# A change to a kernel

A Trainium2 kernel in raw Bass. Each change is traced through the code before it is run; then its result is given, and at the end why.

## The inputs

The reference program's inputs, by name, type and shape:

~~~text
L0_attn_x: float32 [16, 512, 128]
L0_attn_Wq: float32 [128, 128]
L0_attn_bq: float32 [128]
L0_attn_Wk: float32 [128, 128]
L0_attn_bk: float32 [128]
L0_attn_Wv: float32 [128, 128]
L0_attn_bv: float32 [128]
L0_attn_Wo: float32 [128, 128]
L0_attn_norm_w: float32 [8]
L0_ffn_in_proj_w: float32 [384, 128]
L0_ffn_in_proj_b: float32 [384]
L0_ffn_out_proj_w: float32 [128, 128]
L0_ffn_out_proj_b: float32 [128]
L0_ffn_ln1_g: float32 [128]
L0_ffn_ln1_b: float32 [128]
L0_ffn_ln2_g: float32 [128]
L0_ffn_ln2_b: float32 [128]
L0_ffn_wg: float32 [128, 8]
L0_ffn_w1: float32 [8, 128, 512]
L0_ffn_b1: float32 [8, 512]
L0_ffn_w2: float32 [8, 512, 128]
L0_ffn_b2: float32 [8, 128]
~~~

## The kernel

This version passes the check below. Parts that the changes do not touch are left out, as marked.

~~~python
from contextlib import ExitStack
import numpy as np
import concourse.bass as bass
from concourse import mybir
ALU = mybir.AluOpType
ACT = mybir.ActivationFunctionType
F32 = mybir.dt.float32
U32 = mybir.dt.uint32
BF16 = mybir.dt.bfloat16
AX = mybir.AxisListType.X
P = 128
D = 128
LB, NS = 16, 512
# ... lines 14 to 21 left out
E, FF = 8, 512
CAP = LB * NS // E
# ... lines 24 to 26 left out
class Batch:
    def __init__(self, i, off):
        self.i, self.off = i, off
    def next(self, n=1):
        return Batch(self.i, self.off + n)
    def prev(self):
        return Batch(self.i, self.off - 1)
    @property
    def number(self):
        return self.i * 2 + self.off
    @property
    def parity(self):
        return self.off % 2
class Signal:
    def __init__(self, sem, per):
        self.sem, self.per = sem, per
    def by(self, b, n=None):
# ... lines 44 to 59 left out
def packs(sb, t):
    parts, loads = {}, []
    for pack, rows in PACKS.items():
        size = sum(int(np.prod(shape)) for _, shape in rows)
        whole = sb("pack_" + pack, [P, size])
        src = t["pack_" + pack]
        loads.append((whole[:], src.rearrange("(a n) -> a n", a=1).broadcast_to([P, size]) if pack == "wide" else src))
        at = 0
        for name, shape in rows:
            n = int(np.prod(shape))
            view = whole[:, at:at + n]
            if len(shape) == 2:
                view = view.rearrange("p (a b) -> p a b", a=shape[0])
            if len(shape) == 3:
                view = view.rearrange("p (a b c) -> p a b c", a=shape[0], b=shape[1])
            parts[name] = view
            at += n
    return parts, loads
def build(nc, t):
    t = dict(t)
    for name, shape in (("disp", (E * CAP, D)), ("ye", (E * CAP, D)), ("park", (LB, NS, D))):
        t[name] = nc.dram_tensor(name + "_scratch", shape, F32, kind="Internal").ap()
    ctx = ExitStack()
    with ctx:
        def sb(name, shape, dt=F32):
            return ctx.enter_context(nc.sbuf_tensor(name, shape, dt))
        def sem(name):
            return ctx.enter_context(nc.semaphore(name))
        bank = [ctx.enter_context(nc.psum_tensor(f"bank{i}", [P, 512], F32)) for i in range(8)]
        loaded, loads = packs(sb, t)
        ident = loaded["ident"]
        wqkvT = loaded["wqkvT"]
        woT = loaded["woT"]
        ipT = loaded["ipT"]
        opT = loaded["opT"]
        mc = sb("mc", [P, E, 2, D])
        wg = loaded["wg"]
        bqkv = loaded["bqkv"]
        bcol = loaded["bcol"]
        pbcol = sb("pbcol", [P, 1])
        ln = loaded["ln"]
        nw = loaded["norm_w"]
        trig = loaded["trig"]
        b1T = loaded["b1T"]
        rope = sb("rope", [P, 2, TT, DA])
        featw = loaded["featw"]
        jmask = loaded["jmask"]
        blockmask = loaded["blockmask"]
        upper = sb("upper", [P, P], BF16)
        ones = sb("ones", [P, P], BF16)
        first = loaded["first"]
        mhalf = sb("mhalf", [P, TT])
        lneps = sb("lneps", [P, TT])
        b2m = sb("b2m", [TT * E, D + TT])
        eps = sb("eps", [P, 1])
        carry = sb("carry", [P, E])
        everything, lasting = locals(), ctx
        ctx = early = ExitStack()
        with early:
            everything["sb"] = lambda name, shape, dt=F32: early.enter_context(nc.sbuf_tensor(name, shape, dt))
            everything["sem"] = lambda name: lasting.enter_context(nc.semaphore(name))
            soft = softmax_attention(nc, t, bank, everything)
            prep = preparation(nc, t, bank, everything)
        everything["sb"] = lambda name, shape, dt=F32: lasting.enter_context(nc.sbuf_tensor(name, shape, dt))
        squared = squared_attention_and_experts(nc, t, bank, everything)
        program(nc, lasting.enter_context(nc.Block()), prep, soft, squared)
def program(nc, block, prep, soft, squared):
    GATED, SCATTERED, EXPERTS, FINALS = squared.GATED, squared.SCATTERED, squared.EXPERTS, squared.FINALS
    b0 = Batch(0, 0)
    turns = [Batch(0, o) for o in range(NB)]
    s13, s14, s15 = (Batch(0, o) for o in range(NB - 3, NB))
    @block.tensor
    def _(pe):
        prep.first_in(pe)
        soft.zeros_in(pe)
        prep.pe_column()
        soft.pe_step(Batch(0, -3))
        soft.pe_step(Batch(0, -2))
# ... lines 138 to 148 stand in the diff
        squared.pe_xT(b0)
        soft.scores(s15)
        soft.v_bank_free(pe)
        squared.pe_qkv(b0, 0)
        soft.values(s14)
        soft.s_bank_free(pe)
        squared.pe_qkv(b0, 1)
        squared.pe_qkv(b0, 2)
        soft.output(s14)
        squared.pe_qkv(b0, 3)
        soft.pe_step(s15)
        prep.tables_in(pe)
        squared.pe_turn_q(b0)
        squared.pe_turn_k(b0)
        squared.scores_zeroed(pe)
        squared.pe_scores(b0, 0, 0)
        squared.pe_scores(b0, 0, 1)
        squared.pe_state(b0, 0)
        squared.pe_scores(b0, 1, 0)
        soft.banks_free(pe)
        for b in turns:
            squared.pe_body(b)
    @block.sync
    def _(sp):
        soft.load(Batch(0, 0))
        soft.load(Batch(0, 1))
# ... lines 175 to 185 stand in the diff
        for o in range(NB - 6, NB):
            soft.store(Batch(0, o))
        soft.all_stored()
        squared.load_tokens(0)
        for b in turns:
            squared.sp_body(b)
        squared.sp_tail()
        squared.all_stored()
    @block.scalar
    def _(act):
        prep.act_loads()
        act.preload_act_table_set("natural_log_exp_and_others")
        prep.first_in(act)
        soft.zeros_in(act)
        for o in range(-3, NB - 3):
            soft.act_step(Batch(0, o))
        squared.zeros_in(act)
        soft.act_step(s13)
        squared.act_xT(b0)
        soft.act_step(s14)
        squared.act_square_qk(b0)
        soft.copy_o(s15)
        squared.act_rsqrt(b0)
        soft.norm1(s14)
        soft.norm1(s15)
        squared.act_double(b0)
        squared.act_qT(b0)
        squared.act_kT(b0)
        squared.act_vm(b0, 0)
        squared.act_vm(b0, 2)
        soft.front_free(act)
        squared.act_square(b0, 0, 0)
        squared.act_square(b0, 0, 1)
        squared.act_square(b0, 1, 0)
        soft.memory_free(act)
        for b in turns:
            squared.act_body(b)
    @block.gpsimd
    def _(pool):
        zero = pool.to_reg(0.0)
        prep.pool_fill()
        soft.pool_zero()
        soft.zeros_in(pool)
        soft.pool_step(Batch(0, -3))
        soft.pool_step(Batch(0, -2))
        squared.pool_zero()
        soft.pool_step(Batch(0, -1))
        prep.rest_in(pool)
        for o in range(NB - 3):
            soft.pool_step(Batch(0, o))
        squared.pool_rstd(b0)
        soft.pool_step(s13)
        soft.pool_step(s14)
        soft.norm_scale1(s14)
        squared.pool_newton(b0)
        soft.norm_scale1(s15)
        prep.tables_in(pool)
        squared.pool_xxn(b0)
        squared.pool_res(b0)
        squared.pool_rstd(Batch(0, 1))
        soft.front_free(pool)
        squared.pool_mask(b0, 0, 0, zero)
        squared.pool_mask(b0, 0, 1, zero)
        soft.memory_free(pool)
        prep.disp_cleared(pool)
        for b in turns:
            squared.pool_body(b, zero)
        squared.pool_tail()
    @block.vector
    def _(dve):
        soft.zeros_in(dve)
        prep.first_in(dve)
        soft.dve_step(Batch(0, -3))
        prep.dve_column()
        soft.dve_step(Batch(0, -2))
        soft.dve_step(Batch(0, -1))
# ... lines 262 to 271 stand in the diff
        soft.dve_step(s14)
        for c in range(TT):
            squared.dve_qkv(b0, c)
        soft.dve_step(s15)
        squared.dve_ms(b0)
        squared.dve_zero_scores()
        prep.tables_in(dve)
        soft.norm_stats1(s15)
        soft.gain(s14, dve)
        squared.dve_qn(b0)
        soft.shift(s14, dve)
        squared.dve_swap(b0)
        squared.dve_cos(b0)
        soft.gain(s15, dve)
        soft.shift(s15, dve)
        squared.dve_rope(b0)
        squared.dve_qm(b0)
        squared.dve_stats(Batch(0, 1))
        soft.front_free(dve)
        squared.dve_fq(b0, 1)
        squared.dve_fk(b0, 0)
        squared.dve_xn(Batch(0, 1))
        squared.dve_fk(b0, 1)
        soft.memory_free(dve)
        for b in turns:
            squared.dve_body(b)
        squared.dve_tail()
def preparation(nc, t, bank, m):
    ident, opT, mc, rope, nw, b2m, trig, b1T = (m[k] for k in ("ident", "opT", "mc", "rope", "nw", "b2m", "trig", "b1T"))
    sp, pe, act, pool, dve = nc.sync, nc.tensor, nc.scalar, nc.gpsimd, nc.vector
    FC = FF // P
    sb, sem = m["sb"], m["sem"]
    w1T = sb("w1T", [P, E, FC, D])
# ... lines 305 to 311 stand in the diff
    rest += [(m["upper"][:], t["c_upper"]), (b2m[:], t["b2m"])]
    def act_loads():
# ... lines 314 to 329 stand in the diff
        eng.wait_ge(rest_loaded, 16 * len(rest))
    def pool_fill():
        nc.gpsimd.memset(zeros[:], 0.0).then_inc(zeros_set, 1)
        nc.gpsimd.memset(m["mhalf"][:], -0.5)
        nc.gpsimd.memset(m["lneps"][:], LN_EPS)
        nc.gpsimd.memset(m["ones"][:], 1.0)
        nc.gpsimd.memset(m["eps"][:], RMS_EPS)
        nc.gpsimd.memset(m["carry"][:], 0.0)
    def pe_column():
        nc.tensor.matmul(B_PB[:, 0:1], opT[:], m["bcol"][:, 2:3], start=True, stop=True).then_inc(pb_full, 1)
    def dve_column():
        dve.wait_ge(pb_full, 1)
# ... lines 342 to 349 stand in the diff
            nc.tensor.matmul(B_M[:, D:2 * D], b1T[:, e, c:c + 1].broadcast_to([P, P]), w2[:, e, c, :], start=(c == 0), stop=False)
        nc.tensor.matmul(B_M[:, D:2 * D], ident[0:TT * E, e:e + 1].broadcast_to([TT * E, P]), b2m[:, 0:D],
                         start=False, stop=True).then_inc(m_full, 1)
    def expert_read(eng, e):
        eng.wait_ge(m_read, e + 1)
    def dve_expert(e):
        dve.wait_ge(m_full, e + 1)
        nc.vector.tensor_copy(mc[:, e].rearrange("p a d -> p (a d)"), B_M[:, 0:2 * D]).then_inc(m_read, 1)
    def dve_tables():
        for c in range(TT):
            nc.vector.tensor_tensor(rope[:, 0, c, :], trig[:, 0, c, :], nw[:], ALU.mult).then_inc(rope_ready, 1)
            for h in range(2):
                nc.vector.tensor_tensor(rope[:, 1, c, h::2], trig[:, 1, c, h::2], nw[:, 1 - h::2], ALU.mult).then_inc(rope_ready, 1)
    def tables_in(eng):
        eng.wait_ge(rope_ready, 3 * TT)
# ... lines 365 to 371 stand in the diff
    phase.rest_in = rest_in
    phase.pool_fill = pool_fill
    phase.pe_column = pe_column
    phase.dve_column = dve_column
    phase.pe_expert = pe_expert
    phase.expert_read = expert_read
    phase.dve_expert = dve_expert
    phase.dve_tables = dve_tables
    phase.tables_in = tables_in
    return phase
def softmax_attention(nc, t, bank, m):
    ident, ipT, opT, bcol, pbcol, ln, mhalf, lneps, blockmask = (
        m[k] for k in ("ident", "ipT", "opT", "bcol", "pbcol", "ln", "mhalf", "lneps", "blockmask"))
    x, y1_dram = t["x"], t["y1"]
    sb, sem = m["sb"], m["sem"]
    sp, pe, act, pool, dve = nc.sync, nc.tensor, nc.scalar, nc.gpsimd, nc.vector
    def sig(name, per=1):
        return Signal(sem(name), per)
    two = range(2)
    xs = [sb(f"xs{i}", [P, TT, D]) for i in two]
    stats = sb("stats", [P, TT, 6])
    mv = sb("mv", [P, TT, 2])
    rstd = sb("rstd", [P, TT])
    mr = sb("mr", [P, TT])
    nb = sb("nb", [P, TT])
    xn = sb("xn", [P, TT, D])
    xT = [sb(f"xT{i}", [P, TT * P]) for i in two]
    xb = [sb(f"xb{i}", [P, TT * P]) for i in two]
    qT = sb("qT", [P, TT * P])
    kTm = sb("kTm", [P, HB, TT * P])
    v = [sb(f"v{i}", [P, TT, D]) for i in two]
    sc = sb("sc", [P, TT * HB, 32])
    mx = sb("mx", [P, TT * HB])
    ex = sb("ex", [P, TT * HB, 32])
    sm = sb("sm", [P, TT * HB])
    rs = sb("rs", [P, TT * HB])
    pr = sb("pr", [P, TT * HB, 32])
    pT = sb("pT", [P, TT * HB, P])
    oT = sb("oT", [P, TT * P])
    stats1 = sb("stats1", [P, TT, 6])
    mv1 = sb("mv1", [P, TT, 2])
    rstd1 = sb("rstd1", [P, TT])
    mr1 = sb("mr1", [P, TT])
    nb1 = sb("nb1", [P, TT])
    none = sb("none", [P, TT])
    yn = sb("yn", [P, TT, D])
    yg = sb("yg", [P, TT, D])
    y1 = [sb(f"y1_{i}", [P, TT, D]) for i in two]
    x_loaded = [Signal(sem(f"a_x_loaded{i}"), 0) for i in two]
    stored = [Signal(sem(f"a_y1_stored{i}"), 0) for i in two]
    zeroed = sig("a_zeroed")
    alone = sem("a_alone")
    s = {n: sig("a_" + n, per) for n, per in dict(
        stats=TT, mv=TT, veps=1, rstd=1, mr=1, nb=1, xn=TT, xT_full=1, xT=1, xb=1, q_full=1, q=1, k_full=1, k=HB, v_full=1, v=1,
        sc_full=1, sc=1, mx=1, sub=1, ex=1, sm=1, rs=1, pr=1, pT=TT, o_full=1, o=1, y_full=1,
        stats1=TT, mv1=TT, veps1=1, rstd1=1, mr1=1, nb1=1, yn=TT, yg=1, y1=1).items()}
    xv = x.rearrange("l (g n t) d -> g n l (t d)", t=TT, n=8)
    yv = y1_dram.rearrange("l (g n t) d -> g n l (t d)", t=TT, n=8)
    B_XT, B_Q, B_K, B_V, B_S, B_O, B_Y = *bank[0:6], bank[6:8]
    def there(b):
        return not isinstance(b.i, int) or 0 <= b.number < NB
    def load(b):
        if not (isinstance(b.i, int) and b.number < 2):
            sp.wait_ge(s["xn"].sem, s["xn"].by(b.next(-2)))
        sp.dma_start(xs[b.parity][:].rearrange("p t d -> p (t d)"), xv[b.number]).then_inc(x_loaded[b.parity].sem, 16)
    def store(b):
        sp.wait_ge(s["y1"].sem, s["y1"].by(b))
        sp.dma_start(yv[b.number], y1[b.parity][:].rearrange("p t d -> p (t d)")).then_inc(stored[b.parity].sem, 16)
    def all_stored():
        for o in two:
            sp.wait_ge(stored[o].sem, 16 * (NB // 2) + 1)
    def turn_x(b):
        pe.wait_ge(s["xn"].sem, s["xn"].by(b))
        pe.wait_ge(s["xT"].sem, s["xT"].by(b.prev()))
        for c in range(TT):
            last = nc.tensor.transpose(B_XT[:, c * P:(c + 1) * P], xn[:, c, :], ident[:])
        last.then_inc(s["xT_full"].sem, 1)
    def project_qk(b):
        pe.wait_ge(s["xT"].sem, s["xT"].by(b))
        pe.wait_ge(s["q"].sem, s["q"].by(b.prev()))
        nc.tensor.matmul(B_Q[:], ipT[:, 0:D], xT[b.parity][:], start=True, stop=True).then_inc(s["q_full"].sem, 1)
        pe.wait_ge(s["k"].sem, s["k"].by(b.prev()))
        nc.tensor.matmul(B_K[:], ipT[:, D:2 * D], xT[b.parity][:], start=True, stop=True).then_inc(s["k_full"].sem, 1)
    def project_v(b):
        pe.wait_ge(s["v"].sem, s["v"].by(b.prev()))
        for c in range(TT):
            last = nc.tensor.matmul(B_V[:, c * D:(c + 1) * D], xT[b.parity][:, c * P:(c + 1) * P],
                                    ipT[:, 2 * D:3 * D], start=True, stop=True)
        last.then_inc(s["v_full"].sem, 1)
    def scores(b):
        pe.wait_ge(s["q"].sem, s["q"].by(b))
        pe.wait_ge(s["k"].sem, s["k"].by(b))
        pe.wait_ge(s["sc"].sem, s["sc"].by(b.prev()))
        for c in range(TT):
            for k in range(4):
                a = c * P + 32 * k
                last = nc.tensor.matmul(B_S[32 * k:32 * k + 32, c * P:(c + 1) * P], qT[:, a:a + 32],
                                        kTm[:, :, a:a + 32], start=True, stop=True)
        last.then_inc(s["sc_full"].sem, 1)
    def values(b):
        pe.wait_ge(s["v"].sem, s["v"].by(b))
        pe.wait_ge(s["pT"].sem, s["pT"].by(b))
        pe.wait_ge(s["o"].sem, s["o"].by(b.prev()))
        for c in range(TT):
            for h in range(HB):
                last = nc.tensor.matmul(B_O[32 * h:32 * h + 32, c * P:(c + 1) * P], v[b.parity][:, c, 32 * h:32 * h + 32],
                                        pT[:, c * HB + h, :], start=True, stop=True)
        last.then_inc(s["o_full"].sem, 1)
    def output(b):
        pe.wait_ge(s["o"].sem, s["o"].by(b))
        pe.wait_ge(s["xb"].sem, s["xb"].by(b))
        pe.wait_ge(s["yn"].sem, s["yn"].by(b.next(-2)))
        for c in range(TT):
            nc.tensor.matmul(B_Y[b.parity][:, c * D:(c + 1) * D], oT[:, c * P:(c + 1) * P], opT[:], start=True, stop=False)
# ... lines 486 to 498 stand in the diff
            project_v(b.next(2))
        if there(b):
            output(b)
    def copy_xT(b):
        act.wait_ge(s["xT_full"].sem, s["xT_full"].by(b))
        act.wait_ge(s["v_full"].sem, s["v_full"].by(b.next(-2)))
        act.wait_ge(s["xb"].sem, s["xb"].by(b.next(-2)))
        nc.scalar.activation(xT[b.parity][:], B_XT[:], ACT.Copy).then_inc(s["xT"].sem, 1)
    def copy_qk(b):
        act.wait_ge(s["q_full"].sem, s["q_full"].by(b))
        act.wait_ge(s["sc_full"].sem, s["sc_full"].by(b.prev()))
        nc.scalar.activation(qT[:], B_Q[:], ACT.Identity, bias=bcol[:, 0:1]).then_inc(s["q"].sem, 1)
        act.wait_ge(s["k_full"].sem, s["k_full"].by(b))
        for h in range(HB):
            r = slice(32 * h, 32 * h + 32)
            nc.scalar.activation(kTm[r, h, :], B_K[r, :], ACT.Identity, bias=bcol[r, 1:2]).then_inc(s["k"].sem, 1)
    def copy_v(b):
        act.wait_ge(s["v_full"].sem, s["v_full"].by(b))
        act.wait_ge(s["o_full"].sem, s["o_full"].by(b.next(-2)))
        nc.scalar.activation(v[b.parity][:].rearrange("p t d -> p (t d)"), B_V[:], ACT.Copy).then_inc(s["v"].sem, 1)
    def exps(b):
        act.wait_ge(s["sub"].sem, s["sub"].by(b))
        act.wait_ge(s["pr"].sem, s["pr"].by(b.prev()))
        nc.scalar.activation(ex[:].rearrange("p a k -> p (a k)"), sc[:].rearrange("p a k -> p (a k)"), ACT.Exp).then_inc(s["ex"].sem, 1)
    def copy_o(b):
        act.wait_ge(s["o_full"].sem, s["o_full"].by(b))
        act.wait_ge(s["y_full"].sem, s["y_full"].by(b.prev()))
        nc.scalar.activation(oT[:], B_O[:], ACT.Copy).then_inc(s["o"].sem, 1)
    def norm(b):
        act.wait_ge(s["nb"].sem, s["nb"].by(b))
        act.wait_ge(s["xT_full"].sem, s["xT_full"].by(b.prev()))
        for c in range(TT):
            nc.scalar.activation(xn[:, c, :], xs[b.parity][:, c, :], ACT.Identity, bias=nb[:, c:c + 1],
                                 scale=rstd[:, c:c + 1]).then_inc(s["xn"].sem, 1)
    def norm1(b):
        act.wait_ge(s["nb1"].sem, s["nb1"].by(b))
        act.wait_ge(s["yg"].sem, s["yg"].by(b.prev()))
        for c in range(TT):
            nc.scalar.activation(yn[:, c, :], B_Y[b.parity][:, c * D:(c + 1) * D], ACT.Identity, bias=nb1[:, c:c + 1],
                                 scale=rstd1[:, c:c + 1]).then_inc(s["yn"].sem, 1)
    def act_step(b):
        if there(b.next(2)):
            copy_xT(b.next(2))
        if there(b.next()):
            copy_v(b.next())
        if there(b.next(2)):
            copy_qk(b.next(2))
        if there(b.next()):
            exps(b.next())
        if there(b):
            copy_o(b)
        if there(b.next(3)):
            norm(b.next(3))
        if there(b.prev()):
            norm1(b.prev())
    def norm_scale(b):
        pool.wait_ge(s["mv"].sem, s["mv"].by(b))
        pool.wait_ge(s["xn"].sem, s["xn"].by(b.prev()))
        nc.gpsimd.tensor_tensor(rstd[:], mv[:, :, 1], lneps[:], ALU.add).then_inc(s["veps"].sem, 1)
        pool.wait_ge(s["veps"].sem, s["veps"].by(b))
        nc.gpsimd.tensor_tensor(rstd[:], rstd[:], mhalf[:], ALU.pow).then_inc(s["rstd"].sem, 1)
        pool.wait_ge(s["rstd"].sem, s["rstd"].by(b))
        nc.gpsimd.tensor_tensor(mr[:], mv[:, :, 0], rstd[:], ALU.mult).then_inc(s["mr"].sem, 1)
        pool.wait_ge(s["mr"].sem, s["mr"].by(b))
        nc.gpsimd.tensor_tensor(nb[:], none[:], mr[:], ALU.subtract).then_inc(s["nb"].sem, 1)
    def norm_scale1(b):
        pool.wait_ge(s["mv1"].sem, s["mv1"].by(b))
        pool.wait_ge(s["yn"].sem, s["yn"].by(b.prev()))
        nc.gpsimd.tensor_tensor(rstd1[:], mv1[:, :, 1], lneps[:], ALU.add).then_inc(s["veps1"].sem, 1)
        pool.wait_ge(s["veps1"].sem, s["veps1"].by(b))
        nc.gpsimd.tensor_tensor(rstd1[:], rstd1[:], mhalf[:], ALU.pow).then_inc(s["rstd1"].sem, 1)
        pool.wait_ge(s["rstd1"].sem, s["rstd1"].by(b))
        nc.gpsimd.tensor_tensor(mr1[:], mv1[:, :, 0], rstd1[:], ALU.mult).then_inc(s["mr1"].sem, 1)
        pool.wait_ge(s["mr1"].sem, s["mr1"].by(b))
        nc.gpsimd.tensor_tensor(nb1[:], none[:], mr1[:], ALU.subtract).then_inc(s["nb1"].sem, 1)
    def probs(b):
        pool.wait_ge(s["rs"].sem, s["rs"].by(b))
        pool.wait_ge(s["pT"].sem, s["pT"].by(b.prev()))
        nc.gpsimd.tensor_tensor(pr[:], ex[:], rs[:].unsqueeze(2).broadcast_to([P, TT * HB, 32]), ALU.mult).then_inc(s["pr"].sem, 1)
    def gain(b, eng):
        eng.wait_ge(s["yn"].sem, s["yn"].by(b))
        eng.wait_ge(s["y1"].sem, s["y1"].by(b.prev()))
        eng.tensor_tensor(yg[:], yn[:], ln[:, 0, :].unsqueeze(1).broadcast_to([P, TT, D]), ALU.mult).then_inc(s["yg"].sem, 1)
    def shift(b, eng):
        eng.wait_ge(s["yg"].sem, s["yg"].by(b))
        done = b.i * 16 + 16 * (b.off // 2)
        if not isinstance(b.i, int) or done > 0:
            eng.wait_ge(stored[b.parity].sem, done + 1)
        eng.tensor_tensor(y1[b.parity][:], yg[:], ln[:, 1, :].unsqueeze(1).broadcast_to([P, TT, D]), ALU.add).then_inc(s["y1"].sem, 1)
    def pool_step(b):
        if there(b.next(3)):
            norm_scale(b.next(3))
        if there(b.prev()):
            norm_scale1(b.prev())
        if there(b.next()):
            probs(b.next())
        if there(b.prev()):
            gain(b.prev(), pool)
            shift(b.prev(), pool)
    def pool_zero():
        nc.gpsimd.memset(none[:], 0.0)
        nc.gpsimd.memset(kTm[:], 0.0)
        nc.gpsimd.memset(pT[:], 0.0).then_inc(zeroed.sem, 1)
    def zeros_in(eng):
        eng.wait_ge(zeroed.sem, zeroed.by(Batch(0, 0)))
    def norm_stats(b):
        dve.wait_ge(x_loaded[b.parity].sem, b.i * 16 + 16 * (b.off // 2 + 1))
        dve.wait_ge(s["mr"].sem, s["mr"].by(b.prev()))
        for c in range(TT):
            nc.vector.bn_stats(stats[:, c, :], xs[b.parity][:, c, :]).then_inc(s["stats"].sem, 1)
        dve.wait_ge(s["stats"].sem, s["stats"].by(b))
        dve.sem_inc(alone, 1)
        for c in range(TT):
            nc.vector.bn_aggr(mv[:, c, :], stats[:, c, :]).then_inc(s["mv"].sem, 1)
    def copy_xb(b):
        dve.wait_ge(s["xT"].sem, s["xT"].by(b))
        dve.wait_ge(s["y_full"].sem, s["y_full"].by(b.next(-2)))
        nc.vector.tensor_scalar(xb[b.parity][:], xT[b.parity][:], pbcol[:], None, ALU.add).then_inc(s["xb"].sem, 1)
    def norm_stats1(b):
        dve.wait_ge(s["y_full"].sem, s["y_full"].by(b))
        dve.wait_ge(s["mr1"].sem, s["mr1"].by(b.prev()))
        for c in range(TT):
            nc.vector.bn_stats(stats1[:, c, :], B_Y[b.parity][:, c * D:(c + 1) * D]).then_inc(s["stats1"].sem, 1)
        dve.wait_ge(s["stats1"].sem, s["stats1"].by(b))
        dve.sem_inc(alone, 1)
        for c in range(TT):
            nc.vector.bn_aggr(mv1[:, c, :], stats1[:, c, :]).then_inc(s["mv1"].sem, 1)
    def softmax_top(b):
        dve.wait_ge(s["sc_full"].sem, s["sc_full"].by(b))
        dve.wait_ge(s["ex"].sem, s["ex"].by(b.prev()))
        nc.vector.scalar_tensor_tensor(out=sc[:], in0=B_S[:].rearrange("p (a k) -> p a k", k=32), scalar=float(DB) ** -0.5,
                                       in1=blockmask[:].unsqueeze(1).broadcast_to([P, TT * HB, 32]),
                                       op0=ALU.mult, op1=ALU.add).then_inc(s["sc"].sem, 1)
        dve.wait_ge(s["sc"].sem, s["sc"].by(b))
        nc.vector.tensor_reduce(mx[:], sc[:], AX, ALU.max).then_inc(s["mx"].sem, 1)
        dve.wait_ge(s["mx"].sem, s["mx"].by(b))
        nc.vector.tensor_tensor(sc[:], sc[:], mx[:].unsqueeze(2).broadcast_to([P, TT * HB, 32]), ALU.subtract).then_inc(s["sub"].sem, 1)
    def softmax_sum(b):
        dve.wait_ge(s["ex"].sem, s["ex"].by(b))
        nc.vector.tensor_reduce(sm[:], ex[:], AX, ALU.add).then_inc(s["sm"].sem, 1)
        dve.wait_ge(s["sm"].sem, s["sm"].by(b))
        dve.wait_ge(s["pr"].sem, s["pr"].by(b.prev()))
        nc.vector.reciprocal(rs[:], sm[:]).then_inc(s["rs"].sem, 1)
    def turn_probs(b):
        dve.wait_ge(s["pr"].sem, s["pr"].by(b))
        dve.wait_ge(s["o_full"].sem, s["o_full"].by(b.prev()))
        for k in range(4):
            r = slice(32 * k, 32 * k + 32)
            nc.vector.transpose(pT[r, :, r], pr[r, :, :]).then_inc(s["pT"].sem, 1)
# ... lines 648 to 661 stand in the diff
            softmax_sum(b.next())
    def k_bank_free(eng):
        eng.wait_ge(s["k"].sem, s["k"].by(Batch(0, NB - 1)))
    def q_bank_free(eng):
        eng.wait_ge(s["q"].sem, s["q"].by(Batch(0, NB - 1)))
    def v_bank_free(eng):
        eng.wait_ge(s["v"].sem, s["v"].by(Batch(0, NB - 1)))
    def s_bank_free(eng):
        eng.wait_ge(s["sc"].sem, s["sc"].by(Batch(0, NB - 1)))
    def front_free(eng):
        eng.wait_ge(s["y_full"].sem, s["y_full"].by(Batch(0, NB - 1)))
    def banks_free(eng):
        eng.wait_ge(s["yn"].sem, s["yn"].by(Batch(0, NB - 1)))
    def memory_free(eng):
        eng.wait_ge(s["y1"].sem, s["y1"].by(Batch(0, NB - 1)))
        for o in two:
            eng.wait_ge(stored[o].sem, 16 * (NB // 2) + 1)
    phase = Phase()
    phase.signals = [*s.values(), zeroed, *stored]
    phase.load = load
    phase.store = store
    phase.all_stored = all_stored
    phase.pe_step = pe_step
    phase.act_step = act_step
    phase.pool_step = pool_step
    phase.dve_step = dve_step
    phase.pool_zero = pool_zero
    phase.zeros_in = zeros_in
    phase.banks_free = banks_free
    phase.k_bank_free = k_bank_free
    phase.q_bank_free = q_bank_free
    phase.v_bank_free = v_bank_free
    phase.s_bank_free = s_bank_free
    phase.front_free = front_free
    phase.scores = scores
    phase.values = values
    phase.output = output
    phase.norm_stats1 = norm_stats1
    phase.norm_scale1 = norm_scale1
    phase.copy_o = copy_o
    phase.norm1 = norm1
    phase.gain = gain
    phase.shift = shift
    phase.memory_free = memory_free
    return phase
class Ring:
    def __init__(self, banks, passed, released):
        self.banks, self.passed, self.released, self.order = banks, passed, released, {}
    def take(self, pe, name, b):
        k = len(self.order)
        assert (name, b.number) not in self.order
        self.order[name, b.number] = k
        if k >= len(self.banks):
            prior, of = list(self.order)[k - len(self.banks)]
            signal, n = self.released[prior]
            pe.wait_ge(signal.sem, signal.by(Batch(0, of), n))
        return self.banks[k % len(self.banks)]
    def at(self, eng, name, b):
        k = self.order[name, b.number]
        eng.wait_ge(self.passed, k + 1)
        return self.banks[k % len(self.banks)]
def squared_attention_and_experts(nc, t, bank, m):
    ident, wqkvT, woT, mc, wg, bqkv, ln, rope, featw, jmask = (
        m[k] for k in ("ident", "wqkvT", "woT", "mc", "wg", "bqkv", "ln", "rope", "featw", "jmask"))
    upper, ones, first, mhalf, lneps, eps, carry = (m[k] for k in ("upper", "ones", "first", "mhalf", "lneps", "eps", "carry"))
    x, y1_dram, out, disp, ye, park = t["x"], t["y1"], t["out"], t["disp"], t["ye"], t["park"]
    H2 = 2 * HA
    W = OFF * DA
    sb, sem = m["sb"], m["sem"]
    sp, pe, act, pool, dve = nc.sync, nc.tensor, nc.scalar, nc.gpsimd, nc.vector
    two = range(2)
    GB = 4
    GC = GB * TT
    NE = E * CAP // 512
# ... lines 736 to 800 left out
    f = {n: Signal(sem("f_" + n), per) for n, per in dict(
        y1T=1, lg=1, gate=len(GATE), ge=1, sums=len(SUMS), slots=len(SLOTS), takenT=1, made=1,
        acc=TT, stats2=TT, mv2=TT, veps2=1, rstd2=1, z=TT, zg=1, outs=1).items()}
    released = {"xT": (s["xT"], 1), "q": (s["qT"], 1), "k": (s["kT"], 1), "out": (s["zo"], 1),
                "y1T": (f["y1T"], 1), "lg": (f["lg"], 1), "rank": (f["slots"], 2), "takenT": (f["takenT"], 1), "made": (f["made"], 1)}
# ... lines 806 to 812 left out
    slots_in = disp.rearrange("(k p r) d -> k p r d", p=P, r=TT)
# ... lines 814 to 816 left out
    def load_x(b):
        if b.number >= 2:
            sp.wait_ge(s["res"].sem, s["res"].by(b.prev().prev()))
        sp.dma_start(xs[b.parity][:], xv[b.number]).then_inc(x_loaded[b.parity], 16)
    def store_park(b):
        sp.wait_ge(s["zo"].sem, s["zo"].by(b))
        sp.dma_start(pv[b.number], zo[b.parity][:]).then_inc(parked_out[b.parity], 16)
    def load_tokens(j):
        if j >= 2:
            sp.wait_ge(scattered[j % 2], 16 * GC * (j // 2))
        for l in range(GB * j, GB * j + GB):
            sp.dma_start(token[l % RING][:], yv[l]).then_inc(token_loaded[j % 2], 16)
    def all_scattered():
        for i in two:
            sp.wait_ge(scattered[i], 16 * GC * (NB // RING))
    def load_taken(k):
        if k >= 3:
            sp.wait_ge(f["takenT"].sem, f["takenT"].by(numbered(k - 3)))
        sp.dma_start(taken[k % 3][:], slots_in[k]).then_inc(taken_loaded[k % 3], 16)
    def store_made(k):
        sp.wait_ge(f["made"].sem, f["made"].by(numbered(k)))
        sp.dma_start(slots_out[k], made[k % 2][:]).then_inc(made_out[k % 2], 16)
# ... lines 839 to 841 left out
    def load_final(l):
        if l >= 2:
            sp.wait_ge(f["acc"].sem, f["acc"].by(numbered(l - 2)))
            sp.wait_ge(f["outs"].sem, f["outs"].by(numbered(l - 2)))
        sp.dma_start(y1[l % 2][:], yv[l]).then_inc(y1_loaded[l % 2], 16)
        if l not in TAIL:
            sp.wait_ge(parked_out[l % 2], 16 * (l // 2 + 1))
            sp.dma_start(parked[l % 2][:], pv[l]).then_inc(park_loaded[l % 2], 16)
    def store_out(l):
        sp.wait_ge(f["outs"].sem, f["outs"].by(numbered(l)))
        sp.dma_start(ov[l], outs[l % 2][:]).then_inc(stored[l % 2], 16)
    def sp_body(b):
# ... lines 854 to 870 left out
        if turn in FINALS:
            one, other = FINALS[turn]
            if one == 0:
                all_made(sp)
# ... lines 875 to 883 left out
    def all_stored():
        for o in two:
            sp.wait_ge(stored[o], 16 * (NB // 2))
    def pe_xT(b):
        pe.wait_ge(s["xn"].sem, s["xn"].by(b))
        to = ring.take(pe, "xT", b)
# ... lines 890 to 894 left out
        to = ring.take(pe, f"qkv{c}", b)
# ... lines 896 to 962 left out
        to = ring.take(pe, "out", b)
# ... lines 964 to 969 left out
        to = ring.take(pe, "y1T", numbered(l))
# ... lines 971 to 975 left out
        to = ring.take(pe, "lg", numbered(l))
# ... lines 977 to 981 left out
        to = ring.take(pe, "rank", numbered(j))
# ... lines 983 to 990 left out
        to = ring.take(pe, "takenT", numbered(k))
# ... lines 992 to 994 left out
    def pe_made(k):
        pe.wait_ge(f["takenT"].sem, f["takenT"].by(numbered(k)))
        to = ring.take(pe, "made", numbered(k))
        src = takenT[k % 2][:].rearrange("p c d -> p (c d)")
        for c in range(TT):
            last = nc.tensor.matmul(to[:, c * D:(c + 1) * D], src[:, c * P:(c + 1) * P], mc[:, k * 512 // CAP, 0, :], start=True, stop=True)
# ... lines 1001 to 1106 left out
        to = qd[:].rearrange("p c h d -> p (c h) d")
# ... lines 1108 to 1248 left out
    def pool_res(b):
        pool.wait_ge(s["xxn"].sem, s["xxn"].by(b))
        nc.gpsimd.tensor_tensor(res[b.parity][:], res[b.parity][:], ln[:, 3, :].unsqueeze(1).broadcast_to([P, TT, D]),
                                ALU.add).then_inc(s["res"].sem, 1)
    def pool_scatter(q):
# ... lines 1254 to 1256 left out
        pool.wait_ge(f["slots"].sem, f["slots"].by(numbered(l // GB), SLOTS.index("to_slot") + 1))
        nc.gpsimd.indirect_dma_start(out=disp, out_offset=bass.IndirectOffsetOnAxis(ap=to_slot[:, q:q + 1], axis=0),
                                     in_=token[l % RING][:, c, :], in_offset=None, bounds_check=E * CAP - 1,
                                     oob_is_err=False).then_inc(scattered[j % 2], 16)
    def pool_gather(l, c):
# ... lines 1262 to 1264 left out
        nc.gpsimd.indirect_dma_start(out=got[l % 2][:, c, :], out_offset=None, in_=ye,
                                     in_offset=bass.IndirectOffsetOnAxis(ap=from_slot[:, q:q + 1], axis=0), bounds_check=E * CAP - 1,
# ... lines 1267 to 1274 left out
    def pool_gain(l):
# ... lines 1276 to 1278 left out
        nc.gpsimd.tensor_tensor(zg[:], z[:], ln[:, 2, :].unsqueeze(1).broadcast_to([P, TT, D]), ALU.mult).then_inc(f["zg"].sem, 1)
    def pool_body(b, zero):
# ... lines 1281 to 1287 left out
        if turn:
            pool_mask(b, 0, 0, zero)
            if one is not None:
                if one == 0:
                    pool.wait_ge(f["slots"].sem, f["slots"].by(numbered(NB // GB - 1), SLOTS.index("from_slot") + 1))
# ... lines 1293 to 1375 left out
    def dve_qn(b):
        dve.wait_ge(s["rr"].sem, s["rr"].by(b))
        dve.wait_ge(s["qr"].sem, s["qr"].by(b.prev()))
        nc.vector.tensor_tensor(qn[:], qkv[b.parity][:, :, 0:2 * D].rearrange("p c (h d) -> p c h d", d=DA),
                                rr[:].unsqueeze(3).broadcast_to([P, TT, H2, DA]), ALU.mult).then_inc(s["qn"].sem, 1)
    def dve_swap(b):
        dve.wait_ge(s["qn"].sem, s["qn"].by(b))
        for e in two:
            nc.vector.tensor_tensor(t2[:, :, :, e::2], qn[:, :, :, 1 - e::2],
                                    rope[:, 1, :, e::2].unsqueeze(2).broadcast_to([P, TT, H2, DA // 2]), ALU.mult).then_inc(s["t2"].sem, 1)
    def dve_cos(b):
        dve.wait_ge(s["ms"].sem, s["ms"].by(b))
        nc.vector.tensor_tensor(t1[:], qn[:], rope[:, 0].unsqueeze(2).broadcast_to([P, TT, H2, DA]), ALU.mult).then_inc(s["t1"].sem, 1)
# ... lines 1389 to 1441 left out
    def dve_gate(j):
# ... lines 1443 to 1448 left out
        nc.vector.tensor_tensor(sh[:], lg[:], top[:].unsqueeze(2).broadcast_to([P, GC, E]), ALU.subtract).then_inc(f["gate"].sem, 1)
        dve.wait_ge(f["gate"].sem, f["gate"].by(b, GATE.index("sh") + 1))
        nc.vector.scalar_tensor_tensor(out=pick[:], in0=sh[:], scalar=0.0, in1=first[:].unsqueeze(1).broadcast_to([P, GC, E]),
# ... lines 1452 to 1455 left out
        nc.vector.tensor_tensor(oh[:], pick[:], best[:].unsqueeze(2).broadcast_to([P, GC, E]), ALU.is_equal).then_inc(f["gate"].sem, 1)
# ... lines 1457 to 1467 left out
    def dve_slots(j):
# ... lines 1469 to 1471 left out
        nc.vector.tensor_tensor(loc[:], src[:, 0:GC * E].rearrange("p (c e) -> p c e", c=GC),
                                carry[:].unsqueeze(1).broadcast_to([P, GC, E]), ALU.add).then_inc(f["slots"].sem, 1)
        dve.wait_ge(f["slots"].sem, f["slots"].by(b, SLOTS.index("loc") + 1))
        nc.vector.tensor_tensor(carry[:], src[:, GC * E:(GC + 1) * E], carry[:], ALU.add).then_inc(f["slots"].sem, 1)
        nc.vector.tensor_tensor(pick[:], loc[:], oh[:], ALU.mult).then_inc(f["slots"].sem, 1)
        dve.wait_ge(f["slots"].sem, f["slots"].by(b, SLOTS.index("lo") + 1))
        nc.vector.tensor_reduce(ls[:], pick[:], AX, ALU.add).then_inc(f["slots"].sem, 1)
        dve.wait_ge(f["slots"].sem, f["slots"].by(b, SLOTS.index("ls") + 1))
        nc.vector.tensor_scalar(kp[:], ls[:], float(CAP), None, ALU.is_lt).then_inc(f["slots"].sem, 1)
        nc.vector.scalar_tensor_tensor(out=s0[:], in0=best[:], scalar=-float(CAP), in1=ls[:], op0=ALU.mult, op1=ALU.add).then_inc(f["slots"].sem, 1)
        dve.wait_ge(f["slots"].sem, f["slots"].by(b, SLOTS.index("kp") + 1))
        dve.wait_ge(f["slots"].sem, f["slots"].by(b, SLOTS.index("s0") + 1))
        dve.wait_ge(f["sums"].sem, f["sums"].by(b, SUMS.index("gr") + 1))
        nc.vector.tensor_tensor(w[:, mine], kp[:], gr[:], ALU.mult).then_inc(f["slots"].sem, 1)
        nc.vector.scalar_tensor_tensor(out=s1[:], in0=kp[:], scalar=-float(E * CAP), in1=s0[:], op0=ALU.mult, op1=ALU.add).then_inc(f["slots"].sem, 1)
        nc.vector.tensor_scalar(s2[:], s0[:], float(E * CAP), float(E * CAP - 1), ALU.add, ALU.min).then_inc(f["slots"].sem, 1)
        dve.wait_ge(f["slots"].sem, f["slots"].by(b, SLOTS.index("s1") + 1))
        dve.wait_ge(f["slots"].sem, f["slots"].by(b, SLOTS.index("s2") + 1))
        nc.vector.tensor_scalar(to_slot[:, mine], s1[:], float(2 * E * CAP), None, ALU.add).then_inc(f["slots"].sem, 1)
        nc.vector.tensor_copy(from_slot[:, mine], s2[:]).then_inc(f["slots"].sem, 1)
    def dve_made(k):
# ... lines 1493 to 1495 left out
        nc.vector.tensor_tensor(made[k % 2][:], src[:].rearrange("p (c d) -> p c d", c=TT),
                                mc[:, k * 512 // CAP, 1, :].unsqueeze(1).broadcast_to([P, TT, D]), ALU.add).then_inc(f["made"].sem, 1)
# ... lines 1498 to 1613 left out
    phase = Phase()
    phase.signals = [*s.values(), *f.values(), zeroed]
    phase.GATED, phase.SCATTERED, phase.EXPERTS, phase.FINALS = GATED, SCATTERED, EXPERTS, FINALS
    phase.load_x, phase.load_tokens, phase.sp_body, phase.sp_tail, phase.all_stored = load_x, load_tokens, sp_body, sp_tail, all_stored
    phase.pe_xT, phase.pe_qkv, phase.pe_turn_q, phase.pe_turn_k = pe_xT, pe_qkv, pe_turn_q, pe_turn_k
    phase.pe_scores, phase.pe_state, phase.pe_body = pe_scores, pe_state, pe_body
    phase.act_xT, phase.act_square_qk, phase.act_rsqrt, phase.act_double = act_xT, act_square_qk, act_rsqrt, act_double
    phase.act_qT, phase.act_kT, phase.act_vm, phase.act_square, phase.act_body = act_qT, act_kT, act_vm, act_square, act_body
    phase.pool_rstd, phase.pool_newton, phase.pool_xxn, phase.pool_res = pool_rstd, pool_newton, pool_xxn, pool_res
    phase.pool_mask, phase.pool_body, phase.pool_tail, phase.pool_zero = pool_mask, pool_body, pool_tail, pool_zero
    phase.zeros_in, phase.scores_zeroed, phase.dve_zero_scores = zeros_in, scores_zeroed, dve_zero_scores
    phase.dve_stats, phase.dve_xn, phase.dve_qkv, phase.dve_ms, phase.dve_qn = dve_stats, dve_xn, dve_qkv, dve_ms, dve_qn
    phase.dve_swap, phase.dve_cos, phase.dve_rope, phase.dve_qm = dve_swap, dve_cos, dve_rope, dve_qm
    phase.dve_fq, phase.dve_fk, phase.dve_body, phase.dve_tail = dve_fq, dve_fk, dve_body, dve_tail
    return phase
def constants():
# ... lines 1630 to 1640 left out
    return {
# ... lines 1642 to 1648 left out
        "first": np.broadcast_to(E - np.arange(E), (P, E)).astype(np.float32).copy(),
# ... lines 1650 to 1653 left out
def laid_out(inputs):
    g = {n.split("_", 1)[1]: np.asarray(inputs["L0_" + n]) for n in _INS}
    fc = FF // P
    arrays = {
        "x": g["x"], "b2m": np.concatenate([np.tile(g["b2"], (TT, 1)), np.arange(TT * E)[:, None] // E == np.arange(TT)[None, :]], 1),
        "w1T": g["w1"].reshape(E, D, fc, P).transpose(3, 0, 2, 1), "w2": g["w2"].reshape(E, fc, P, D).transpose(2, 0, 1, 3),
# ... lines 1660 to 1689 left out
~~~

## The check

Each version is built for the chip and then run in the instruction-level simulator with its race detector on. The run must end, and the outputs must be finite and agree with the reference within bounds. A version can fail by a data race, a semaphore race, a deadlock, NaN or inf, wrong values, a read of memory that it has not written, or a refusal by the build. The simulator fills memory that was never written with NaN and refuses most reads of bytes that still belong to an earlier tile.

## Change 1, to the kernel above

~~~diff
--- before.py
+++ after.py
@@ -138,11 +138,10 @@
         soft.pe_step(Batch(0, -1))
         prep.rest_in(pe)
         for o in range(NB - 3):
-            if 2 <= o < 2 + E:
-                prep.expert_read(pe, o - 2)
-            soft.pe_step(Batch(0, o))
-            if 1 <= o < 1 + E:
-                prep.pe_expert(o - 1)
+            e = o - 2
+            if 1 <= e < 1 + E:
+                prep.expert_read(pe, e - 1)
+            soft.pe_step(Batch(0, o), (lambda: prep.pe_expert(e)) if 0 <= e < E else None)
         soft.pe_step(s13)
         soft.q_bank_free(pe)
         soft.k_bank_free(pe)
@@ -175,11 +174,16 @@
         start(sp, [*soft.signals, *squared.signals])
         for o in range(2, 6):
             soft.load(Batch(0, o))
-        prep.experts_load()
-        prep.clear_disp()
+        prep.expert_load(0)
+        prep.expert_load(1)
         for o in range(6, NB):
             soft.load(Batch(0, o))
+            if o < 12:
+                prep.expert_load(o - 4)
             soft.store(Batch(0, o - 6))
+            if o >= 8:
+                prep.clear_disp(2 * o - 16)
+                prep.clear_disp(2 * o - 15)
         prep.disp_cleared(sp)
         for o in range(2):
             squared.load_x(Batch(0, o))
@@ -262,10 +266,8 @@
         prep.rest_in(dve)
         prep.dve_tables()
         for o in range(NB - 3):
-            if 2 <= o < 2 + E:
-                soft.dve_step(Batch(0, o), lambda: prep.dve_expert(o - 2))
-            else:
-                soft.dve_step(Batch(0, o))
+            e = o - 2
+            soft.dve_step(Batch(0, o), (lambda: prep.dve_expert(e)) if 0 <= e < E else None)
         squared.dve_stats(b0)
         soft.dve_step(s13)
         squared.dve_xn(b0)
@@ -305,7 +307,8 @@
     w2 = sb("w2", [P, E, FC, D])
     zeros = sb("zeros", [P, 512])
     B_PB, B_M = bank[5], bank[0]
-    first_loaded, rest_loaded, experts_loaded = sem("first_loaded"), sem("rest_loaded"), sem("experts_loaded")
+    first_loaded, rest_loaded = sem("first_loaded"), sem("rest_loaded")
+    experts_loaded = [sem(f"experts_loaded{i}") for i in range(E // 2)]
     rope_ready, pb_full, pb_ready = (sem(n) for n in ("rope_ready", "pb_full", "pb_ready"))
     m_full, m_read, zeros_set, disp_zero = (sem(n) for n in ("m_full", "m_read", "zeros_set", "disp_zero"))
     early, *rest = m["loads"]
@@ -314,16 +317,16 @@
         act.dma_start(*early).then_inc(first_loaded, 16)
         for to, src in rest:
             act.dma_start(to, src).then_inc(rest_loaded, 16)
-    def experts_load():
-        for e in range(0, E, 2):
-            sp.dma_start(w1T[:, e:e + 2], t["w1T"][:, e:e + 2]).then_inc(experts_loaded, 16)
-            sp.dma_start(w2[:, e:e + 2], t["w2"][:, e:e + 2]).then_inc(experts_loaded, 16)
-    def clear_disp():
-        sp.wait_ge(zeros_set, 1)
-        sp.dma_start(t["disp"].rearrange("(g p r) d -> p g (r d)", p=P, r=4),
-                     zeros[:].unsqueeze(1).broadcast_to([P, E * CAP // 512, 512])).then_inc(disp_zero, 16)
+    def expert_load(e):
+        sp.dma_start(w1T[:, e], t["w1T"][:, e]).then_inc(experts_loaded[e // 2], 16)
+        sp.dma_start(w2[:, e], t["w2"][:, e]).then_inc(experts_loaded[e // 2], 16)
+    slots = t["disp"].rearrange("(g p r) d -> g p (r d)", p=P, r=4)
+    def clear_disp(g):
+        if g == 0:
+            sp.wait_ge(zeros_set, 1)
+        sp.dma_start(slots[g], zeros[:]).then_inc(disp_zero, 16)
     def disp_cleared(eng):
-        eng.wait_ge(disp_zero, 16)
+        eng.wait_ge(disp_zero, 16 * (E * CAP // 512))
     def first_in(eng):
         eng.wait_ge(first_loaded, 16)
     def rest_in(eng):
@@ -342,8 +345,7 @@
         nc.vector.tensor_tensor(m["pbcol"][:], B_PB[:, 0:1], m["bcol"][:, 3:4], ALU.add).then_inc(pb_ready, 1)
         dve.wait_ge(pb_ready, 1)
     def pe_expert(e):
-        if e == 0:
-            pe.wait_ge(experts_loaded, 16 * E)
+        pe.wait_ge(experts_loaded[e // 2], 64)
         for c in range(FC):
             nc.tensor.matmul(B_M[:, 0:D], w1T[:, e, c, :], w2[:, e, c, :], start=(c == 0), stop=(c == FC - 1))
         for c in range(FC):
@@ -365,7 +367,7 @@
         eng.wait_ge(m_read, E)
     phase = Phase()
     phase.act_loads = act_loads
-    phase.experts_load = experts_load
+    phase.expert_load = expert_load
     phase.clear_disp = clear_disp
     phase.disp_cleared = disp_cleared
     phase.first_in = first_in
@@ -486,13 +488,15 @@
             last = nc.tensor.matmul(B_Y[b.parity][:, c * D:(c + 1) * D], xb[b.parity][:, c * P:(c + 1) * P], ident[:],
                                     start=False, stop=True)
         last.then_inc(s["y_full"].sem, 1)
-    def pe_step(b):
+    def pe_step(b, between=None):
         if there(b.next(2)):
             turn_x(b.next(2))
         if there(b.next(1)):
             scores(b.next(1))
         if there(b.next(2)):
             project_qk(b.next(2))
+        if between:
+            between()
         if there(b):
             values(b)
         if there(b.next(2)):
@@ -648,14 +652,14 @@
     def dve_step(b, between=None):
         if there(b.next(3)):
             norm_stats(b.next(3))
-        if between:
-            between()
         if there(b.next()):
             copy_xb(b.next())
         if there(b):
             turn_probs(b)
         if there(b.next()):
             softmax_top(b.next())
+        if between:
+            between()
         if there(b.prev()):
             norm_stats1(b.prev())
         if there(b.next()):
~~~

### Trace

1. The diff, hunk by hunk.
- Tensor loop: `expert_read` moves to `o - 3`; `pe_expert(e)`, `e = o - 2`, goes inside `pe_step`. Bank 0, `m_full`, `m_read`.
- Sync loop: `expert_load` per expert replaces `experts_load`; 16 single `clear_disp(g)` calls are spread over `o` = 8..15.
- Vector loop: same expert index as before, lambda written differently.
- `preparation`: `experts_loaded` becomes 4 semaphores; new `expert_load`, `slots`, `clear_disp(g)`; `disp_cleared` waits for a new count.
- `pe_expert`: waits 64 on its pair's semaphore on every call.
- `phase.expert_load` is exported.
- `pe_step`: `between` after `project_qk`.
- `dve_step`: `between` moves after `softmax_top`.

2. Constants. The names `s13, s14, s15` for `NB - 3 .. NB - 1` give NB = 16, so the main loops run `o` = 0..12. CAP = 16*512/8 = 1024, E*CAP = 8192, and E*CAP//512 = 16.

3. Tensor loop by hand.
- `o` = 2: e = 0, no read wait, expert 0 inside the step.
- `o` = 3: e = 1, `expert_read(pe, 0)` waits `m_read >= 1`, then expert 1.
- `o` = 9: e = 7, waits `m_read >= 7`, then expert 7.
- `o` = 10: e = 8, `expert_read(pe, 7)` waits 8, no expert.

All eight experts run and all eight reads are awaited. Each lambda is called inside the same iteration, so late binding of `e` sees the right value. The vector loop calls experts 0..7 at `o` = 2..9 too.

4. Does the expert matmul overwrite B_XT, since `B_M` is `bank[0]` and so is B_XT? In step `o`, `turn_x(o+2)` writes bank 0, ACT copies it out, and `project_qk(o+2)` begins with `pe.wait_ge(s["xT"].sem, s["xT"].by(b))`, which is that copy's completion. `between` follows it. In the other direction, `turn_x(o+3)` is preceded by `expert_read` of the expert just written, which waits for DVE's `m_read`. ACT's next read of the bank waits on `xT_full`, after that. DVE's `copy_xb` reads `xT` in SBUF and not the bank. The Trainium skill (PSUM page) makes any two engines on one bank and quadrant a collision, and here each handover has a completion semaphore. Closed.

5. Accumulation bits in bank 0: the first group on columns 0..127 ends before the second group's `start` on 128..255. The skill says such a start clears bits and not data, so the finished group stays intact. Nothing else writes the bank between the groups.

6. Deadlock between DVE and PE? PE step `o`: turn_x, scores(o+1), project_qk(o+2), expert e, values(o). DVE step `o`: norm_stats(o+3), copy_xb(o+1), turn_probs(o), softmax_top(o+1), then the wait for `m_full >= e + 1`.
- `softmax_top(o+1)` needs `sc_full(o+1)`, issued by PE before the expert.
- `turn_probs(o)` needs `pr(o)` from pool step o-1 and `o_full(o-1)` from PE step o-1.
- PE's expert needs `xT(o+2)`: ACT's copy needs `xb(o)` from DVE step o-1 and `v_full(o)` from PE step o-2.
- PE's `expert_read` at step `o` needs DVE's expert of step o-1, which needs PE's expert of step o-1, already issued.
- `values(o)` needs `pT(o)`, which DVE gives before its expert wait.
- The delayed `norm_stats1(o-1)` and `softmax_sum(o+1)` serve pool step `o`, ACT step `o` and later; `turn_x(o+2)` needs `xn(o+2)` from ACT step o-1, ahead of that.

No cycle.

7. Deadlock through the sync queue, now that expert loads sit behind `load` and `store`? Experts 0 and 1 are issued after `load(5)`, which waits `xn(3)`, ACT step 0; PE first needs them at step 2.
- Pair 1 (experts 2, 3) is issued at `o` = 6, 7, behind `store(0)` (`y1(0)`, pool step 1) and `load(7)` (`xn(5)`, ACT step 2). ACT step 2 needs `values(2)`, which follows expert 0 only. PE needs the pair at step 4.
- Pair 2 is issued at `o` = 8, 9, behind `store(2)` (`y1(2)`, pool step 3) and `load(9)` (`xn(7)`, ACT step 4). Step 4's values follow expert 2, already loaded. PE needs it at step 6.
- Pair 3 is issued at `o` = 10, 11, behind `load(11)` (`xn(9)`, ACT step 6) and `store(4)` (`y1(4)`, pool step 5). PE needs it at step 8.

`clear_disp(0)` at `o` = 8 waits `zeros_set`, set by pool's first instruction. `load(8)`, needed by DVE step 5, is behind `store(1)`, pool step 2. Each wait refers to an earlier step.

8. Semaphore counts. Each pair gets 2 experts * 2 DMAs * 16 = 64, and the only wait is 64, the full total. The skill's DMA page warns that intermediate values on a shared semaphore can be met by another DMA's partial completions; a wait for the grand total cannot be. `disp_zero` gets 16 * 16 = 256 and is waited at 256. Calls: `o` = 8 gives g 0, 1; `o` = 11 gives 6, 7; `o` = 15 gives 14, 15. All 16 groups appear once. Three more semaphores are small growth.

9. Shapes. `slots` has 16 groups of [128, 512], and `slots[g]` matches `zeros` [P, 512]. `w1T[:, e]` is [P, FC, D] on both sides, by the transpose in `laid_out`; `w2[:, e]` likewise. Every expert's weights are written by its own two DMAs before the pair's wait; e = 2..7 come at `o` = 6..11 as `o - 4`.

10. `zeros`, `w1T` and `w2` live in the early region, and squared buffers may reuse it; clearing now finishes later. Can a squared write hit `zeros` while a clear reads it? `prep.disp_cleared(sp)` precedes `squared.load_x`, and the stats, xn and later steps for b0 descend from that load. `squared.pool_zero` is the printed exception; it precedes `pool_step(Batch(0, -1))`, and the old clear was issued later, after `load(5)`, with no wait tying it to that memset, so an overlap would already have been a race with the old read. The squared allocations themselves are left out. For the weights, `load(15)` waits `xn(13)`, which descends from DVE's `norm_stats(13)` in step 10, after DVE waited `m_full >= 8` in step 9, so every PE expert read precedes `load_x`.

11. Scatter into `disp`: pool calls `prep.disp_cleared(pool)` before its bodies, now at 256, so all clears have landed. Readers of `mc` sit behind `tables_in` on PE and DVE; its printed tail waits `m_read` for E.

12. Weighing. No race, cycle or wrong count was found. The riskiest new access is the expert matmul into bank 0 in mid-step; `project_qk`'s wait on `s["xT"]` closes it before, and `expert_read(pe, e - 1)` before the next `turn_x` closes it after. The remaining doubt is the unseen overlay of squared buffers. The forecast is a pass.

Verdict before the run: it passes the check (chance of passing: 88 in 100).

### Result

The version passed the check.

## Why change 1 passed

A near version failed with a semaphore race:

~~~text
SemaphoreRace: SP (I-6134) increments semaphore 145:experts_loaded0 from 32 to 48 and is not ordered after PE (I-238)'s wait for it >= 32, which can be met by SP (I-6128) (incremented it to 16), SP (I-6129) (incremented it to 32) and also by SP (I-6129) (incremented it to 32) and this update: on hardware the wait may pass after either.
~~~

From that version to this one (the hunks that bear on the fault; 6 others are left out):

~~~diff
--- before.py
+++ after.py
@@ -312,5 +309,5 @@
     B_PB, B_M = bank[5], bank[0]
     first_loaded, rest_loaded = sem("first_loaded"), sem("rest_loaded")
-    experts_loaded = [sem(f"experts_loaded{i}") for i in range(2)]
+    experts_loaded = [sem(f"experts_loaded{i}") for i in range(E // 2)]
     rope_ready, pb_full, pb_ready = (sem(n) for n in ("rope_ready", "pb_full", "pb_ready"))
     m_full, m_read, zeros_set, disp_zero = (sem(n) for n in ("m_full", "m_read", "zeros_set", "disp_zero"))
@@ -322,6 +319,6 @@
             act.dma_start(to, src).then_inc(rest_loaded, 16)
     def expert_load(e):
-        sp.dma_start(w1T[:, e], t["w1T"][:, e]).then_inc(experts_loaded[e % 2], 16)
-        sp.dma_start(w2[:, e], t["w2"][:, e]).then_inc(experts_loaded[e % 2], 16)
+        sp.dma_start(w1T[:, e], t["w1T"][:, e]).then_inc(experts_loaded[e // 2], 16)
+        sp.dma_start(w2[:, e], t["w2"][:, e]).then_inc(experts_loaded[e // 2], 16)
     slots = t["disp"].rearrange("(g p r) d -> g p (r d)", p=P, r=4)
     def clear_disp(g):
@@ -349,5 +346,5 @@
         dve.wait_ge(pb_ready, 1)
     def pe_expert(e):
-        pe.wait_ge(experts_loaded[e % 2], 32 * (e // 2 + 1))
+        pe.wait_ge(experts_loaded[e // 2], 64)
         for c in range(FC):
             nc.tensor.matmul(B_M[:, 0:D], w1T[:, e, c, :], w2[:, e, c, :], start=(c == 0), stop=(c == FC - 1))
~~~

The weak point is splitting the expert loads over several semaphores while PE waits partway through the stream. `pe.wait_ge(experts_loaded[e // 2], 64)` keeps it right: a pair's semaphore gets two DMAs for each of two experts, 4 * 16 = 64 in all, so no later DMA can add to it and only full completion meets the wait.

The near version used `experts_loaded[e % 2]` with `32 * (e // 2 + 1)`. Semaphore 0 then served experts 0, 2, 4 and 6. PE's wait for expert 0 was >= 32, but expert 2's load raises the same semaphore from 32 to 48, and nothing orders it after that wait or after the increments that the wait counts. The message names this: SP (I-6134) against PE (I-238), with I-6128 and I-6129 the intended increments. Its rule is that a wait must not be reachable by different increments.

The DMA skill page gives the physical reason: each participating engine adds its own part, so a later DMA's early parts can fill the count before an earlier one has landed. That this yields stale weights here is not run.

The moved matmuls into `bank[0]` hold separately: `project_qk` waits for `xT` before them, and `prep.expert_read(pe, e - 1)` stands before the next `turn_x`.

On a chip. No chip run of this version is shown, and a pass in the simulator leaves that open.

The trace in hindsight. The forecast was right. Step 8 decided it: four DMAs of 16 make 64, the only value waited for, and it names the hazard that the near version hit. Steps 3, 4, 6 and 7 recount correctly. Step 10 is false in "with no wait tying it to that memset": the old clear followed `load(5)`, which waits for `xn(3)`; that needs `norm_scale` of batch 3 in pool step 0, issued after `squared.pool_zero()`. Its inference that an overlap "would already have been a race" therefore fails. Step 10 also rested on left-out lines for the squared buffers and the target of that memset. The pass settles its overlay doubt for the simulator only.

To carry over. When a bulk DMA load is split into pieces that share semaphores, check that each wait equals the total that its semaphore ever receives, or that every later increment is ordered after the wait or after the increments that the wait counts.
